# A change to a kernel

A Trainium2 kernel in Tile for eight cores. Each change is traced through the code before it is run; then its result is given, and at the end why.

## The inputs

From the reference program:

~~~python
kernel_name = 'mk_xattn_ffn_d1_seqx_r8_b32f87'
~~~

The reference program's inputs, by name, type and shape, before any split over the cores:

~~~text
x: bfloat16 [16, 128, 256]
ctx_2048: bfloat16 [16, 128, 256]
L0_xattn_time_decay: bfloat16 [256]
L0_xattn_time_first: bfloat16 [256]
L0_ffn_Wg: bfloat16 [16, 256]
L0_ffn_W1: bfloat16 [16, 176, 256]
L0_ffn_W3: bfloat16 [16, 176, 256]
L0_ffn_W2: bfloat16 [16, 256, 176]
L0_ffn_Ws1: bfloat16 [352, 256]
L0_ffn_Ws3: bfloat16 [352, 256]
L0_ffn_Ws2: bfloat16 [256, 352]
~~~

## The kernel

This version passes the check below.

~~~python
import concourse.bass as bass
import concourse.tile as tile
from concourse import mybir
from concourse.masks import make_identity
F32 = mybir.dt.float32
BF16 = mybir.dt.bfloat16
U32 = mybir.dt.uint32
ALU = mybir.AluOpType
ACT = mybir.ActivationFunctionType
AX = mybir.AxisListType
EIGHT = ("core_a", "core_b", "hbm")
GROUPS = [list(range(8))]
CLAMP = 2.0e17
def input_shard_spec():
    return {
        "x": (EIGHT, None, None),
        "ctx_2048": (EIGHT, None, None),
        "L0_ffn_W1": (EIGHT, None, None),
        "L0_ffn_W3": (EIGHT, None, None),
        "L0_ffn_W2": (EIGHT, None, None),
        "L0_ffn_Ws1": (EIGHT, None),
        "L0_ffn_Ws3": (EIGHT, None),
        "L0_ffn_Ws2": (None, EIGHT),
    }
def kernel(tc, ins, outs):
    nc = tc.nc
    with (
        tc.sbuf_pool(name="const", bufs=1) as const,
        tc.sbuf_pool(name="hp", bufs=8) as hp,
        tc.psum_pool(name="ph", bufs=2) as ph,
        tc.psum_pool(name="pm", bufs=2) as pm,
        tc.psum_pool(name="pacc", bufs=2) as pacc,
        tc.manual_schedule(),
    ):
        body(tc, nc, ins, outs[0], const, hp, ph, pm, pacc)
def body(tc, nc, ins, out, const, hp, ph, pm, pacc):
    V, S, G, T = nc.vector, nc.scalar, nc.gpsimd, nc.tensor
    x, ctx = ins["x"], ins["ctx_2048"]
    def sb(shape, dt, name):
        return const.tile(shape, dt, name=name)
    def sb2(shape, dt, name):
        return [const.tile(shape, dt, name=f"{name}{b}") for b in range(2)]
    xt = sb2([128, 256], BF16, "xt")
    ct = sb2([128, 256], BF16, "ct")
    wn = [sb([128, 3, 256], BF16, "w1n"), sb([128, 3, 256], BF16, "w3n")]
    wsn = [sb([44, 256], BF16, "ws1n"), sb([44, 256], BF16, "ws3n")]
    w2n = sb([128, 2, 396], BF16, "w2n")
    ws2 = sb([128, 2, 44], BF16, "ws2")
    tdf = sb([128, 2, 2], BF16, "tdf")
    wgn = sb([16, 256], BF16, "wgn")
    flat = [ins[n].rearrange("e i d -> (e i) d") for n in ("L0_ffn_W1", "L0_ffn_W3")]
    nc.sync.dma_start(out=xt[0][:], in_=x[0])
    nc.scalar.dma_start(out=xt[1][:], in_=x[1])
    for w, eng in ((0, nc.scalar), (1, nc.sync)):
        eng.dma_start(out=wn[w][:, 0:2, :], in_=flat[w][0:256].rearrange("(t p) d -> p t d", p=128))
    S.preload_act_table_set("natural_log_exp_and_others")
    with nc.allow_non_contiguous_dma("small vectors"):
        G.dma_start(out=tdf[:, 0, :], in_=ins["L0_xattn_time_decay"].rearrange("(h p) -> p h", p=128))
    nc.sync.dma_start(out=ct[0][:], in_=ctx[0])
    for w in range(2):
        nc.sync.dma_start(out=wn[w][0:96, 2, :], in_=flat[w][256:352])
    nc.sync.dma_start(out=wsn[0][:], in_=ins["L0_ffn_Ws1"][:])
    nc.sync.dma_start(out=wsn[1][:], in_=ins["L0_ffn_Ws3"][:])
    nc.sync.dma_start(out=ct[1][:], in_=ctx[1])
    nc.sync.dma_start(out=w2n[:, :, 0:176], in_=ins["L0_ffn_W2"][0].rearrange("(k p) i -> p k i", p=128))
    nc.sync.dma_start(out=w2n[:, :, 192:368], in_=ins["L0_ffn_W2"][1].rearrange("(k p) i -> p k i", p=128))
    wl = [sb([128, 512], BF16, "wl0"), sb([128, 512], BF16, "wl1"), sb([128, 560], BF16, "wl2")]
    w2l = [sb([128, 512], BF16, "w2l0"), sb([128, 256], BF16, "w2l1")]
    d2l = sb([12, 256], BF16, "d2l")
    g13 = [sb([128, 8, 512], BF16, "g13a"), sb([128, 8, 512], BF16, "g13b"), sb([128, 8, 560], BF16, "g13c")]
    g2 = [sb([128, 8, 512], BF16, "g2a"), sb([128, 8, 256], BF16, "g2b")]
    gd = sb([96, 256], BF16, "gd")
    every = [sb([128, 8, 256], BF16, "every0"), sb([128, 8, 256], BF16, "every1")]
    pieces = [(g13[0], wl[0]), (g13[1], wl[1]), (g13[2], wl[2]), (g2[0], w2l[0]), (g2[1], w2l[1]), (gd, d2l)]
    epst = sb([128, 1], F32, "epst")
    G.memset(epst[:], 1e-5)
    idf = sb([128, 128], F32, "idf")
    make_identity(nc, idf[:])
    idb = sb([128, 128], BF16, "idb")
    G.tensor_copy(idb[:], idf[:])
    with nc.allow_non_contiguous_dma("small vectors"):
        G.dma_start(out=tdf[:, 1, :], in_=ins["L0_xattn_time_first"].rearrange("(h p) -> p h", p=128))
        G.dma_start(out=ws2[:], in_=ins["L0_ffn_Ws2"].rearrange("(k p) i -> p k i", p=128))
    G.dma_start(out=wgn[:], in_=ins["L0_ffn_Wg"][:])
    with tc.collective(
        replica_groups=GROUPS, shared_outs=[p[0][:] for p in pieces] + [e[:] for e in every], sems=10
    ) as cc:
        rest(tc, nc, out, cc, locals())
def rest(tc, nc, out, cc, env):
    const, hp, ph, pm, pacc = (env[k] for k in ("const", "hp", "ph", "pm", "pacc"))
    V, S, G, T, sb, sb2 = (env[k] for k in ("V", "S", "G", "T", "sb", "sb2"))
    xt, ct, wn, wsn, w2n, ws2, tdf, wgn = (env[k] for k in ("xt", "ct", "wn", "wsn", "w2n", "ws2", "tdf", "wgn"))
    wl, w2l, d2l, g13, g2, gd, every, pieces = (env[k] for k in ("wl", "w2l", "d2l", "g13", "g2", "gd", "every", "pieces"))
    epst, idf, idb = (env[k] for k in ("epst", "idf", "idb"))
    neghalf = sb([128, 1], F32, "neghalf")
    G.memset(neghalf[:], -0.5)
    g8 = sb([128, 2, 8], F32, "g8")
    dl = sb2([128, 2, 128], F32, "dl")
    E = sb2([128, 2, 128], BF16, "E")
    A = sb2([128, 2, 128], F32, "A")
    B = sb2([128, 2, 128], F32, "B")
    for b in range(2):
        G.memset(dl[b][:, :, 0:1], 0.0)
        G.memset(E[b][:, :, 0:1], 1.0)
        G.memset(A[b][:, :, 0:1], 0.0)
        G.memset(B[b][:, :, 0:1], 0.0)
    G.memset(g8[:], -3.0e38)
    iota4 = sb([128, 16, 4], F32, "iota4")
    G.iota(iota4[:], pattern=[[1, 16], [0, 4]], base=0, channel_multiplier=0, allow_small_or_imprecise_dtypes=True)
    st = sb2([128, 6], F32, "st")
    mv = sb2([128, 2], F32, "mv")
    rs = sb2([128, 1], F32, "rs")
    kt = sb2([128, 256], F32, "kt")
    v = sb2([128, 2, 128], BF16, "v")
    wv = sb([128, 2], F32, "wv")
    nwv = sb([128, 2], F32, "nwv")
    uv = sb([128, 2], F32, "uv")
    kp = [None, None]
    vp = [None, None]
    wlv = [t[:, 0:512].rearrange("p (k w c) -> p k w c", k=2, w=2) for t in wl]
    wld = wl[2][:, 512:560].rearrange("p (k w c) -> p k w c", k=2, w=2)
    def rstd(b):
        S.activation(rs[b][:], mv[b][:, 1:2], ACT.Ln, bias=epst[:])
        S.activation(rs[b][:], rs[b][:], ACT.Exp, scale=-0.5)
    def centre(b):
        if b == 0:
            kp[0] = [pool.tile([128, 128], F32, name="kp", tag=t)[:] for pool, t in ((pacc, "acc"), (ph, "h1"))]
        else:
            both = pacc.tile([128, 2, 128], F32, name="kp", tag="acc")
            kp[1] = [both[:, h, :] for h in range(2)]
            V.tensor_scalar(kt[b][:], xt[b][:], mv[b][:, 0:1], rs[b][:], ALU.subtract, ALU.mult)
        for h in range(2):
            c = slice(h * 128, (h + 1) * 128)
            if b == 0:
                V.tensor_scalar(kt[b][:, c], xt[b][:, c], mv[b][:, 0:1], rs[b][:], ALU.subtract, ALU.mult)
            T.transpose(kp[b][h], kt[b][:, c], idf[:])
    def vtrans(b):
        vp[b] = pm.tile([128, 2, 128], BF16, name="vp", tag="m")
        for h in range(2):
            T.transpose(vp[b][:, h, :], ct[b][:, h * 128 : (h + 1) * 128], idb[:])
    pwa = ph.tile([128, 2, 2, 256], BF16, name="pwa", tag="h1")
    pwb = ph.tile([128, 2, 2, 140], BF16, name="pwb", tag="h3")
    def wtrans(t, w):
        for k in range(2):
            T.transpose(pwa[:, k, w, t * 128 : (t + 1) * 128], wn[w][:, t, k * 128 : (k + 1) * 128], idb[:])
    def wtrans2(w):
        for k in range(2):
            T.transpose(pwb[:, k, w, 0:96], wn[w][0:96, 2, k * 128 : (k + 1) * 128], idb[0:96, 0:96])
            T.transpose(pwb[:, k, w, 96:140], wsn[w][:, k * 128 : (k + 1) * 128], idb[0:44, 0:44])
    V.bn_stats(st[0][:], xt[0][:])
    V.bn_aggr(mv[0][:], st[0][:])
    rstd(0)
    S.activation(nwv[:], tdf[:, 0, :], ACT.Exp)
    V.bn_stats(st[1][:], xt[1][:])
    V.bn_aggr(mv[1][:], st[1][:])
    rstd(1)
    wtrans(0, 0)
    wtrans(0, 1)
    centre(0)
    V.tensor_scalar(wv[:], nwv[:], -1.0, None, ALU.mult)
    V.tensor_tensor(uv[:], tdf[:, 1, :], nwv[:], ALU.subtract)
    vtrans(0)
    S.copy(wlv[0], pwa[:, :, :, 0:128])
    centre(1)
    for w in range(2):
        wtrans(1, w)
    for w in range(2):
        wtrans2(w)
    vtrans(1)
    wgt = sb([128, 2, 16], BF16, "wgt")
    S.copy(v[0][:], vp[0][:])
    sent = [0]
    def send(n):
        for _ in range(n):
            i = sent[0]
            sent[0] += 1
            dst, src = pieces[i]
            pat = "R p f -> S p R f" if i < 5 else "R p f -> S (R p) f"
            inc = cc.remote_dma_broadcast_einops(dst[:], src[:], remote_sem=cc.sems[i], repeat=pat)
            cc.wait_inc(cc.sems[i], inc, acquire=[dst[:]])
    send(1)
    P = sb2([128, 2, 128], F32, "P")
    X1 = sb2([128, 2, 128], BF16, "X1")
    X2 = sb2([128, 2, 128], BF16, "X2")
    e2v = sb2([128, 2, 128], BF16, "e2v")
    Ev = sb2([128, 2, 128], F32, "Ev")
    D = sb2([128, 2, 128], F32, "D")
    y = sb2([128, 2, 128], F32, "y")
    yp = [None, None]
    x1 = sb2([128, 256], F32, "x1")
    xn = sb2([128, 256], F32, "xn")
    xnt = sb2([128, 2, 128], BF16, "xnt")
    xnl = sb2([128, 2, 128], BF16, "xnl")
    def wkv_max(b):
        for h in range(2):
            V.tensor_tensor_scan(P[b][:, h, :], kp[b][h], wv[:, h : h + 1].to_broadcast([128, 128]), -1.0e38, ALU.max, ALU.add)
        for h in range(2):
            V.tensor_tensor(dl[b][:, h, 1:], kp[b][h][:, 1:], P[b][:, h, :-1], ALU.subtract)
    def wkv_exp(b, which):
        for i in which:
            if i == 0:
                S.activation(X2[b][:], dl[b][:], ACT.Exp)
            elif i == 1:
                S.activation(X1[b][:], dl[b][:], ACT.Exp, scale=-1.0)
            else:
                for h in range(2):
                    S.activation(E[b][:, h, 1:], dl[b][:, h, 1:], ACT.Exp, bias=uv[:, h : h + 1])
    def wkv_min(b, eng):
        V.tensor_scalar(X2[b][:], X2[b][:], 1.0, None, ALU.min)
        V.tensor_scalar(X1[b][:], X1[b][:], 1.0, None, ALU.min)
        eng.tensor_tensor(e2v[b][:], X2[b][:], v[b][:], ALU.mult)
    def wkv_clamp(b, eng):
        eng.tensor_scalar(E[b][:, :, 1:], E[b][:, :, 1:], CLAMP, None, ALU.min)
    def wkv_scan(b, dst, add, halves=(0, 1)):
        for h in halves:
            V.tensor_tensor_scan(dst[b][:, h, 1:], X1[b][:, h, 0:127], add[b][:, h, 0:127], 0.0, ALU.mult, ALU.add)
    def wkv_den(b):
        for s in ((slice(0, 1), slice(1, 2)) if b == 0 else (slice(0, 2),)):
            V.tensor_tensor(D[b][:, s], B[b][:, s], E[b][:, s], ALU.add)
        G.tensor_tensor(Ev[b][:], E[b][:], v[b][:], ALU.mult)
        S.activation(D[b][:], D[b][:], ACT.Ln)
        S.activation(D[b][:], D[b][:], ACT.Exp, scale=-1.0)
    def wkv_y(b):
        for h in range(2):
            V.tensor_tensor(A[b][:, h], A[b][:, h], Ev[b][:, h], ALU.add)
        yp[b] = pacc.tile([128, 256], F32, name="yp", tag="acc") if b else pm.tile([128, 256], F32, name="yp", tag="m")
        T.matmul(yp[b][:], idb[:], xt[b][:], start=True, stop=False)
        for h in range(2):
            V.tensor_tensor(y[b][:, h], A[b][:, h], D[b][:, h], ALU.mult)
            T.matmul(yp[b][:, h * 128 : (h + 1) * 128], y[b][:, h, :], idf[:], is_transpose=True, start=False, stop=(h == 1))
    st2 = sb2([128, 2, 6], F32, "st2")
    def ln2_sums(b):
        for h in range(2):
            V.bn_stats(st2[b][:, h], yp[b][:, h * 128 : (h + 1) * 128])
    def ln2_rstd(b):
        V.bn_aggr(mv[b][:], st2[b][:])
        if b == 0:
            S.activation(rs[b][:], mv[b][:, 1:2], ACT.Ln, bias=epst[:])
            S.activation(rs[b][:], rs[b][:], ACT.Exp, scale=-0.5)
        else:
            G.tensor_scalar(rs[b][:], mv[b][:, 1:2], 1e-5, None, ALU.add)
            G.tensor_tensor(rs[b][:], rs[b][:], neghalf[:], ALU.pow)
    xp = [None, None]
    diag = sb([128, 128], F32, "diag")
    def ln2_centre(h):
        c = slice(h * 128, (h + 1) * 128)
        V.tensor_scalar(xn[0][:, c], yp[0][:, c], mv[0][:, 0:1], None, ALU.subtract)
    def ln2_turn(h):
        xp[0] = xp[0] or [pool.tile([128, 128], F32, name="xp", tag=t) for pool, t in ((pm, "m"), (pacc, "acc"))]
        T.matmul(xp[0][h][:], xn[0][:, h * 128 : (h + 1) * 128], diag[:], start=True, stop=True)
    def ln2_v(b, h):
        c = slice(h * 128, (h + 1) * 128)
        V.tensor_scalar(xn[b][:, c], yp[b][:, c], mv[b][:, 0:1], rs[b][:], ALU.subtract, ALU.mult)
    def ln2_t(b, h):
        if h == 0:
            xp[b] = pm.tile([128, 2, 128], F32, name="xp", tag="m")
        T.transpose(xp[b][:, h, :], xn[b][:, h * 128 : (h + 1) * 128], idf[:])
    def keep(b):
        S.copy(x1[b][:], yp[b][:])
    def fill(n):
        for _ in range(n):
            T.matmul(warm[:], idb[:], wl[0][:, 0:256], start=True, stop=True)
    G.tensor_copy(
        w2n[:, :, 0:384].rearrange("p k (g c) -> p k g c", c=192)[:, :, :, 176:192],
        ws2[:, :, 0:32].rearrange("p k (g c) -> p k g c", c=16),
    )
    G.tensor_copy(w2n[:, :, 384:396], ws2[:, :, 32:44])
    pw2 = ph.tile([128, 4, 256], BF16, name="pw2", tag="h3")
    for t in range(4):
        n = 128 if t < 3 else 12
        for k in range(2):
            T.transpose(pw2[0:n, t, k * 128 : (k + 1) * 128], w2n[:, k, t * 128 : t * 128 + n], idb[:])
    pg = ph.tile([128, 2, 16], BF16, name="pg", tag="h1")
    for k in range(2):
        T.transpose(pg[:, k, :], wgn[:, k * 128 : (k + 1) * 128], idb[0:16, 0:16])
    warm = pacc.tile([128, 256], F32, name="warm", tag="acc")
    wkv_max(0)
    wkv_exp(0, (0, 1, 2))
    wkv_max(1)
    fill(5)
    wkv_exp(1, (0, 2))
    S.copy(wlv[1][:, :, :, 0:48], pwa[:, :, :, 128:176])
    S.copy(wlv[1][:, :, :, 64:128], pwa[:, :, :, 176:240])
    wkv_min(0, V)
    wkv_scan(0, B, X2, (0,))
    wkv_clamp(0, V)
    wkv_scan(0, B, X2, (1,))
    wkv_den(0)
    wkv_scan(0, A, e2v)
    wkv_exp(1, (1,))
    S.copy(v[1][:], vp[1][:])
    S.copy(wlv[1][:, :, :, 48:64], pwb[:, :, :, 96:112])
    wkv_y(0)
    fill(9)
    S.copy(wlv[2][:, :, :, 0:16], pwa[:, :, :, 240:256])
    S.copy(wlv[2][:, :, :, 16:112], pwb[:, :, :, 0:96])
    S.copy(wlv[2][:, :, :, 112:128], pwb[:, :, :, 112:128])
    S.copy(wld, pwb[:, :, :, 128:140])
    wkv_clamp(1, G)
    send(1)
    wkv_min(1, G)
    S.copy(wgt[:], pg[:])
    S.copy(w2l[1][:], pw2[:, 2, :])
    wkv_scan(1, B, X2, (0,))
    ln2_sums(0)
    ln2_rstd(0)
    S.mul(diag[:], idf[:], rs[0][:])
    wkv_scan(1, B, X2, (1,))
    send(1)
    ln2_centre(0)
    wkv_den(1)
    ln2_centre(1)
    S.preload_act_table_set("silu_and_others")
    for h in range(2):
        ln2_turn(h)
    wkv_scan(1, A, e2v, (0,))
    V.tensor_copy(d2l[:], pw2[0:12, 3, :])
    for h in range(2):
        V.tensor_copy(xnt[0][:, h], xp[0][h][:])
    V.tensor_copy(w2l[0][:], pw2[:, 0:2, :].rearrange("p t c -> p (t c)"))
    send(3)
    wkv_scan(1, A, e2v, (1,))
    CB = [[sb([128, 8, 128], BF16, f"CB{b}{e}") for e in range(3)] for b in range(2)]
    for b in range(2):
        G.memset(CB[b][1][32:64], 1.0)
    cdram = nc.dram_tensor("cdram", [2, 2, 8, 128], BF16)
    cT = sb2([16, 128], BF16, "cT")
    cb = sb2([128, 16], BF16, "cb")
    def logits(b):
        lp = pacc.tile([128, 16], F32, name="lp", tag="acc")
        for i, part in enumerate((xnt[b], xnl[b])):
            for k in range(2):
                T.matmul(lp[:], part[:, k, :], wgt[:, k, :], start=(i + k == 0), stop=(i + k == 2))
        return lp
    def gate(b, lp):
        t = lambda shape, dt, name: const.tile(shape, dt, name=f"{name}{b}")
        g4 = lambda ap: ap.rearrange("p (g c) -> p g c", c=4)
        V.tensor_reduce(g8[:, b, 0:4], g4(lp[:]), AX.X, ALU.max)
        yield
        m8 = t([128, 8], F32, "m8")
        V.max(m8[:], g8[:, b])
        yield
        nb = t([128, 1], F32, "nb")
        V.tensor_scalar(nb[:], m8[:, 0:1], -0.5, None, ALU.mult)
        i8 = t([128, 8], U32, "i8")
        V.max_index(i8[:], m8[:], g8[:, b])
        yield
        th = t([128, 16], F32, "th")
        S.activation(th[:], lp[:], ACT.Tanh, bias=nb[:], scale=0.5)
        yield
        oh = t([128, 4, 2], F32, "oh")
        V.tensor_tensor(oh[:], iota4[:, 0:4, 0:2], i8[:, 0:2].unsqueeze(1).to_broadcast([128, 4, 2]), ALU.not_equal)
        yield
        gm = t([128, 4], F32, "gm")
        V.tensor_reduce(gm[:], oh[:], AX.X, ALU.min)
        den = t([128, 16], F32, "den")
        V.tensor_scalar(den[:], th[:], -1.0, 1.0, ALU.mult, ALU.add)
        yield
        ml = t([128, 16], F32, "ml")
        V.scalar_tensor_tensor(g4(ml[:]), gm[:].unsqueeze(2).to_broadcast([128, 4, 4]), -1.0e30, g4(lp[:]), ALU.mult, ALU.add)
        V.reciprocal(den[:], den[:])
        yield
        m8b = t([128, 8], F32, "m8b")
        V.max(m8b[:], ml[:])
        ex = t([128, 16], F32, "ex")
        sm = t([128, 1], F32, "sm")
        V.scalar_tensor_tensor(ex[:], th[:], 1.0, den[:], ALU.add, ALU.mult, accum_out=sm[:])
        yield
        i8b = t([128, 8], U32, "i8b")
        V.max_index(i8b[:], m8b[:], ml[:])
        V.reciprocal(sm[:], sm[:])
        yield
        ohb = t([128, 16, 4], F32, "ohb")
        V.tensor_tensor(ohb[:], iota4[:], i8b[:, 0:4].unsqueeze(1).to_broadcast([128, 16, 4]), ALU.is_equal)
        yield
        sel = t([128, 16], F32, "sel")
        V.tensor_reduce(sel[:], ohb[:], AX.X, ALU.add)
        yield
        V.scalar_tensor_tensor(cb[b][:], ex[:], sm[:], sel[:], ALU.mult, ALU.mult)
        yield
    cp = [None, None]
    def turn(b):
        cp[b] = pm.tile([16, 128], BF16, name="cp", tag="m")
        T.transpose(cp[b][:], cb[b][:], idb[:])
    def spread(b):
        S.copy(cT[b][:], cp[b][:])
        nc.sync.dma_start(out=cdram[b].rearrange("e r t -> r e t"), in_=cT[b][:])
    def cast(b, t):
        for lo, hi, e in (((0, 128, 0),), ((0, 48, 0), (64, 128, 1)), ((0, 112, 1),))[t]:
            nc.sync.dma_start(
                out=CB[b][t][lo:hi].rearrange("p r t -> p (r t)"),
                in_=cdram[b, e].rearrange("r t -> (r t)").partition_broadcast(hi - lo),
            )
    gd13 = sb([128, 2, 2, 96], BF16, "gd13")
    H = sb2([128, 24, 128], BF16, "H")
    groups = [(j, q) for j in range(3) for q in range(2)] + [(3, 0)]
    HD = sb([96, 2, 128], BF16, "HD")
    pp = {}
    def mm1(b, gi, between=None):
        j, q = groups[gi]
        pp[b, gi] = [ph.tile([128, 4, 128], F32, name=f"p{w}", tag=("h1", "h3")[w]) for w in range(2)]
        for w in range(2):
            if w and between is not None:
                between()
            first = (b, gi, w) == (0, 0, 0)
            ik = [(i, k) for i in range(4) for k in range(2)]
            if first:
                ik.sort(key=lambda t: t[1])
            for n, (i, k) in enumerate(ik):
                lhs = g13[j][:, q * 4 + i, (k * 2 + w) * 128 : (k * 2 + w + 1) * 128]
                start, stop = (n == 0, n == 7) if first else (k == 0, k == 1)
                T.matmul(pp[b, gi][w][:, i, :], lhs, xnt[b][:, k, :], start=start, stop=stop)
    def mmd():
        pp["d"] = [ph.tile([96, 2, 128], F32, name=f"pd{w}", tag=("h1", "h3")[w]) for w in range(2)]
        for w in range(2):
            for b in range(2):
                for k in range(2):
                    T.matmul(pp["d"][w][:, b, :], gd13[:, k, w, :], xnt[b][:, k, :], start=(k == 0), stop=(k == 1))
    ss = {}
    def sil(*key, via_act=False, between=None):
        p1, p3 = pp.pop(key if len(key) > 1 else key[0])
        s = hp.tile(list(p1.shape), BF16, name="s", tag="sd" if key[0] == "d" else "s")[:]
        S.activation(s, p1[:], ACT.Silu)
        if between is not None:
            between()
        p3 = p3[:]
        if via_act:
            t = hp.tile(list(p3.shape), BF16, name="h3s", tag="h3d" if key[0] == "d" else "h3s")[:]
            S.copy(t, p3)
            p3 = t
        ss[key] = s, p3
    def h3(*key, eng=None):
        dst = HD[:] if key[0] == "d" else H[key[0]][:, key[1] * 4 : key[1] * 4 + 4, :]
        (eng or V).tensor_tensor(dst, *ss.pop(key), ALU.mult)
    def scale(b, gi, eng):
        j, q = groups[gi]
        hi = (128, 128, 112)[j]
        hh = H[b][0:hi, gi * 4 : gi * 4 + 4, :]
        eng.tensor_tensor(hh, hh, CB[b][j][0:hi, q * 4 : q * 4 + 4, :], ALU.mult)
    acc = {}
    def stage2(b, gi, d0=0, d1=256, first=None, last_=None):
        first = gi == 0 if first is None else first
        last_ = gi == 6 if last_ is None else last_
        j, q = groups[gi]
        n = 4 if j < 3 else 1
        if (b, d0) not in acc:
            pool, tag = (pm, "m") if d0 else (pacc, "acc")
            acc[b, d0] = pool.tile([128, d1 - d0], F32, name="acc", tag=tag)
        for i in range(n):
            r = q * 4 + i
            lhs = HD[:, b, :] if j == 3 else H[b][:, gi * 4 + i, :]
            rhs = gd[:, d0:d1] if j == 3 else (
                g2[0][:, r, j * 256 + d0 : j * 256 + d1] if j < 2 else g2[1][:, r, d0:d1])
            T.matmul(acc[b, d0][:], lhs, rhs, start=(first and i == 0), stop=(last_ and i == n - 1))
    adds = []
    osb = sb2([128, 256], BF16, "osb")
    ov = out.rearrange("(r b) t d -> b t r d", b=2)
    def share(i, b, d0, d1):
        adds.append(V.tensor_tensor(osb[b][:, d0:d1], acc[b, d0][:], x1[b][:, d0:d1], ALU.add))
        dst = every[b][:, :, d0:d1]
        inc = cc.remote_dma_broadcast_einops(dst, osb[b][:, d0:d1], remote_sem=cc.sems[6 + i], repeat="R p f -> S p R f")
        cc.wait_inc(cc.sems[6 + i], inc, acquire=[dst])
    def store(b, eng=nc.sync, r0=0, r1=8):
        return eng.dma_start(out=ov[b][:, r0:r1], in_=every[b][:, r0:r1])
    step = lambda g, n: [next(g, None) for _ in range(n)]
    mm1(0, 0)
    sil(0, 0, via_act=True)
    mm1(0, 1)
    wkv_y(1)
    for h in range(2):
        V.tensor_tensor(xnl[0][:, h], xp[0][h][:], xnt[0][:, h], ALU.subtract)
    g0 = gate(0, logits(0))
    sil(0, 1, via_act=True)
    ln2_sums(1)
    ln2_rstd(1)
    h3(0, 0, eng=G)
    step(g0, 1)
    mm1(0, 2)
    step(g0, 1)
    h3(0, 1)
    step(g0, 1)
    sil(0, 2, via_act=True, between=lambda: step(g0, 1))
    keep(0)
    step(g0, 2)
    for h in range(2):
        ln2_v(1, h)
    step(g0, 2)
    mm1(0, 3)
    sil(0, 3, via_act=True)
    G.tensor_copy(
        gd13[:].rearrange("p k w (r c) -> p (k w) r c", c=12),
        g13[2][:, :, 512:560].rearrange("p r (a c) -> p a r c", c=12),
    )
    h3(0, 2, eng=G)
    h3(0, 3, eng=G)
    def early():
        ln2_t(1, 0)
        ln2_t(1, 1)
    mm1(0, 4, between=early)
    V.tensor_copy(xnt[1][:], xp[1][:])
    step(g0, 1)
    V.tensor_tensor(xnl[1][:], xp[1][:], xnt[1][:], ALU.subtract)
    step(g0, 3)
    sil(0, 4, via_act=True)
    lp1 = []
    mm1(0, 5, between=lambda: lp1.append(logits(1)))
    turn(0)
    g1 = gate(1, lp1[0])
    step(g1, 3)
    def late():
        step(g1, 1)
        spread(0)
        cast(0, 0)
    sil(0, 5, via_act=True, between=late)
    h3(0, 5, eng=G)
    step(g1, 1)
    h3(0, 4)
    step(g1, 7)
    mm1(1, 0)
    sil(1, 0, via_act=True)
    h3(1, 0, eng=G)
    mm1(1, 1)
    sil(1, 1, via_act=True)
    mm1(1, 2, between=lambda: turn(1))
    spread(1)
    cast(0, 2)
    cast(0, 1)
    for t in (0, 2, 1):
        cast(1, t)
    h3(1, 1)
    sil(1, 2, via_act=True)
    mm1(1, 3)
    h3(1, 2)
    scale(0, 0, V)
    scale(0, 1, V)
    sil(1, 3, via_act=True)
    mmd()
    scale(0, 5, G)
    h3(1, 3)
    sil("d", via_act=True)
    mm1(1, 4)
    h3("d")
    sil(1, 4, via_act=True)
    scale(0, 4, V)
    h3(1, 4)
    scale(0, 2, V)
    scale(0, 3, V)
    for gi in (0, 1, 6, 4, 5, 2, 3):
        stage2(0, gi, last_=gi == 3)
    mm1(1, 5)
    keep(1)
    sil(1, 5)
    scale(1, 0, V)
    scale(1, 1, V)
    scale(1, 4, G)
    share(0, 0, 0, 256)
    store(0, r1=1)
    scale(1, 2, V)
    scale(1, 3, V)
    h3(1, 5)
    scale(1, 5, V)
    order = (0, 1, 6, 4, 2, 3, 5)
    for i, (d0, d1) in enumerate(((0, 160), (160, 208), (208, 256))):
        for gi in order:
            stage2(1, gi, d0, d1, first=gi == order[0], last_=gi == order[-1])
        share(1 + i, 1, d0, d1)
    late = store(0, eng=S, r0=1)
    tc.add_manual_dep(
        late.ins,
        adds[-2].ins.name,
        mybir.DependencyInfo(mybir.DependencyClass.Sync, mybir.DependencyReason.DATA),
        reason="the last exchange goes first",
    )
    store(1)
~~~

## The check

Each version is built for the chip and then run in the instruction-level simulator with its race detector on. The run must end, and the outputs must be finite and agree with the reference within bounds. A version can fail by a data race, a semaphore race, a deadlock, NaN or inf, wrong values, a read of memory that it has not written, or a refusal by the build. The simulator fills memory that was never written with NaN and refuses most reads of bytes that still belong to an earlier tile. Tile gives a tile its slot at its first write; tiles of one tag take their slots in the order in which the code first writes them, while other ready work may be reordered; a deadlock over slots is found when the kernel is built.

## Change 1, to the kernel above

~~~diff
--- before.py
+++ after.py
@@ -99,14 +99,6 @@
     E = sb2([128, 2, 128], BF16, "E")
     A = sb2([128, 2, 128], F32, "A")
     B = sb2([128, 2, 128], F32, "B")
-    for b in range(2):
-        G.memset(dl[b][:, :, 0:1], 0.0)
-        G.memset(E[b][:, :, 0:1], 1.0)
-        G.memset(A[b][:, :, 0:1], 0.0)
-        G.memset(B[b][:, :, 0:1], 0.0)
-    G.memset(g8[:], -3.0e38)
-    iota4 = sb([128, 16, 4], F32, "iota4")
-    G.iota(iota4[:], pattern=[[1, 16], [0, 4]], base=0, channel_multiplier=0, allow_small_or_imprecise_dtypes=True)
     st = sb2([128, 6], F32, "st")
     mv = sb2([128, 2], F32, "mv")
     rs = sb2([128, 1], F32, "rs")
@@ -128,7 +120,7 @@
         else:
             both = pacc.tile([128, 2, 128], F32, name="kp", tag="acc")
             kp[1] = [both[:, h, :] for h in range(2)]
-            V.tensor_scalar(kt[b][:], xt[b][:], mv[b][:, 0:1], rs[b][:], ALU.subtract, ALU.mult)
+            G.tensor_scalar(kt[b][:], xt[b][:], mv[b][:, 0:1], rs[b][:], ALU.subtract, ALU.mult)
         for h in range(2):
             c = slice(h * 128, (h + 1) * 128)
             if b == 0:
@@ -162,6 +154,14 @@
     vtrans(0)
     S.copy(wlv[0], pwa[:, :, :, 0:128])
     centre(1)
+    for b in range(2):
+        G.memset(dl[b][:, :, 0:1], 0.0)
+        G.memset(E[b][:, :, 0:1], 1.0)
+        G.memset(A[b][:, :, 0:1], 0.0)
+        G.memset(B[b][:, :, 0:1], 0.0)
+    G.memset(g8[:], -3.0e38)
+    iota4 = sb([128, 16, 4], F32, "iota4")
+    G.iota(iota4[:], pattern=[[1, 16], [0, 4]], base=0, channel_multiplier=0, allow_small_or_imprecise_dtypes=True)
     for w in range(2):
         wtrans(1, w)
     for w in range(2):
@@ -194,6 +194,7 @@
     def wkv_max(b):
         for h in range(2):
             V.tensor_tensor_scan(P[b][:, h, :], kp[b][h], wv[:, h : h + 1].to_broadcast([128, 128]), -1.0e38, ALU.max, ALU.add)
+    def wkv_diff(b):
         for h in range(2):
             V.tensor_tensor(dl[b][:, h, 1:], kp[b][h][:, 1:], P[b][:, h, :-1], ALU.subtract)
     def wkv_exp(b, which):
@@ -275,48 +276,49 @@
         T.transpose(pg[:, k, :], wgn[:, k * 128 : (k + 1) * 128], idb[0:16, 0:16])
     warm = pacc.tile([128, 256], F32, name="warm", tag="acc")
     wkv_max(0)
+    wkv_diff(0)
     wkv_exp(0, (0, 1, 2))
     wkv_max(1)
-    fill(5)
-    wkv_exp(1, (0, 2))
+    fill(3)
     S.copy(wlv[1][:, :, :, 0:48], pwa[:, :, :, 128:176])
     S.copy(wlv[1][:, :, :, 64:128], pwa[:, :, :, 176:240])
+    S.copy(wlv[1][:, :, :, 48:64], pwb[:, :, :, 96:112])
     wkv_min(0, V)
     wkv_scan(0, B, X2, (0,))
     wkv_clamp(0, V)
     wkv_scan(0, B, X2, (1,))
     wkv_den(0)
     wkv_scan(0, A, e2v)
-    wkv_exp(1, (1,))
     S.copy(v[1][:], vp[1][:])
-    S.copy(wlv[1][:, :, :, 48:64], pwb[:, :, :, 96:112])
-    wkv_y(0)
-    fill(9)
     S.copy(wlv[2][:, :, :, 0:16], pwa[:, :, :, 240:256])
     S.copy(wlv[2][:, :, :, 16:112], pwb[:, :, :, 0:96])
-    S.copy(wlv[2][:, :, :, 112:128], pwb[:, :, :, 112:128])
-    S.copy(wld, pwb[:, :, :, 128:140])
-    wkv_clamp(1, G)
     send(1)
+    wkv_y(0)
+    fill(7)
+    wkv_diff(1)
+    wkv_exp(1, (0, 1))
     wkv_min(1, G)
-    S.copy(wgt[:], pg[:])
-    S.copy(w2l[1][:], pw2[:, 2, :])
-    wkv_scan(1, B, X2, (0,))
     ln2_sums(0)
     ln2_rstd(0)
     S.mul(diag[:], idf[:], rs[0][:])
-    wkv_scan(1, B, X2, (1,))
+    wkv_exp(1, (2,))
+    S.copy(wlv[2][:, :, :, 112:128], pwb[:, :, :, 112:128])
+    S.copy(wld, pwb[:, :, :, 128:140])
+    S.copy(wgt[:], pg[:])
+    S.copy(w2l[1][:], pw2[:, 2, :])
+    wkv_clamp(1, G)
+    ln2_centre(0)
+    ln2_centre(1)
+    wkv_scan(1, B, X2)
     send(1)
-    ln2_centre(0)
     wkv_den(1)
-    ln2_centre(1)
     S.preload_act_table_set("silu_and_others")
     for h in range(2):
         ln2_turn(h)
-    wkv_scan(1, A, e2v, (0,))
-    V.tensor_copy(d2l[:], pw2[0:12, 3, :])
     for h in range(2):
         V.tensor_copy(xnt[0][:, h], xp[0][h][:])
+    V.tensor_copy(d2l[:], pw2[0:12, 3, :])
+    wkv_scan(1, A, e2v, (0,))
     V.tensor_copy(w2l[0][:], pw2[:, 0:2, :].rearrange("p t c -> p (t c)"))
     send(3)
     wkv_scan(1, A, e2v, (1,))
~~~

### Trace

1. Hunks in order, no judgement.
   - Hunk 1 deletes the `G.memset` block for dl, E, A, B, the g8 memset and the iota4 tile with its `G.iota`.
   - Hunk 2 moves the kt[1] `tensor_scalar` in `centre(1)` from V to G; operands are xt[1], mv[1], rs[1], all SBUF.
   - Hunk 3 puts the hunk 1 block after `centre(1)`.
   - Hunk 4 splits `wkv_diff` out of `wkv_max`; it reads kp (PSUM) and P, and writes dl.
   - Hunk 5 reorders the middle section: fills become 3 and 7 (tag acc, bank of warm); `wkv_diff(1)`, `wkv_exp(1, …)`, the wlv, wld, wgt and w2l copies, the sends, `ln2_centre`, `wkv_clamp(1, G)`, the B scan and the d2l copy all move.

2. Is anything from the deleted block read before it is written in its new place? The first reader of dl[0] column 0 is `S.activation(X2[b][:], dl[b][:], ACT.Exp)` in `wkv_exp(0, …)`, traced well after `centre(1)`. E column 0 is first read in `wkv_den(0)`, as are columns 0 of B; A column 0 is first read by `wkv_scan(0, A, …)`'s successor `wkv_y`, and the scans write only `1:`. B[…, 0:127] is not an operand of the scan; `add` is X2 or e2v. g8 is read by `V.max` inside `gate`, and its memset precedes the reduce into `0:4`. iota4 is still a local of `rest`, bound before `gate` runs. Each read follows its writer, and Tile adds the cross-engine waits.

3. Is kt[1] legal on G? xt[1] is BF16 SBUF, kt[1] F32 SBUF, and both `[128, 1]` scalars are F32 SBUF. No operand is in PSUM; the Trainium skill's PSUM page forbids GpSimd only there. The skill does not say that pointer scalars are refused on this engine. The reader is `T.transpose(kp[b][h], kt[b][:, c], idf[:])`, a tracked dependency.

4. Can G now block itself? G takes kt[1], which needs mv[1] from V and rs[1] from S. On S, `rstd(1)` precedes `S.copy(wlv[0], …)` and every exponential. S later waits on G's memset of dl[0], but rs[1] needs nothing from that memset. G waits for S, then S for G's later work: a chain with no return edge.

5. Are all differences still taken? `wkv_max(0)` is followed by `wkv_diff(0)`. `wkv_max(1)` writes P[1] both halves; `wkv_diff(1)` comes after `wkv_y(0)` and `fill(7)`, before `wkv_exp(1, (0, 1))`. P[1] has its own const tile and nobody rewrites it. So dl[1] is complete before both exponentials and before `wkv_exp(1, (2,))`.

6. kp[1] stays alive longer: does tag acc (2 slots) choke? First writes in order are kp[0][0], the pair for kp[1], warm, then xp[0][1] in `ln2_turn(1)`, then yp[1].
   - Slot a: kp[0][0], freed by `wkv_diff(0)`; warm takes it at `fill(3)`.
   - Slot b: kp[1], freed by `wkv_diff(1)`; xp[0][1] takes it.
   - yp[1] needs warm freed, and `fill(7)` is the last use of warm.

   T reaches `fill(3)` needing only V's `wkv_diff(0)`, and V reaches `wkv_diff(1)` needing no acc tile in between. V passes `wkv_y(0)` first, which waits on S and G for D and Ev, not on yp; `ln2_sums(0)` comes after the diff. No cycle.

7. Tag m: vp[0], vp[1], yp[0], xp[0][0]. yp[0] takes the slot freed by `S.copy(v[0][:], vp[0][:])`. xp[0][0] needs the slot of vp[1], freed by `S.copy(v[1][:], vp[1][:])`, traced before `wkv_y(0)`. Closed.

8. Tags h1 and h3. h1 receives pwa, kp[0][1], pg; kp[0][1] ends at `wkv_diff(0)`, pwa at the `wlv[2][:, :, :, 0:16]` copy. If pg had to take the slot of pwa, would S be stuck? S before that copy needs `wkv_den(0)` inputs, kp[1], vp[1] and pwb transposes. T issues all of those before pg in its queue, so S gets through. h3 holds pwb and pw2 in two slots; `mm1(0, 0)` waits for the last pwb reader, the `wld` copy, which lies before the third send.

9. Are the send sources whole? Piece 1 (wl[1]): columns 0:48, 64:128 and 48:64 are all copied before the second `send(1)`. Piece 2 (wl[2]): 0:16 and 16:112 early, 112:128 and wld before the third `send(1)`. The last `send(3)` takes w2l[0], w2l[1], d2l; `S.copy(w2l[1][:], pw2[:, 2, :])`, `V.tensor_copy(d2l[:], …)` and the w2l[0] copy all stand above it. Total is still 1+1+1+3 = 6, with sems 0 to 5 in the same order on each core.

10. Batch 1 arithmetic order. X2 and X1 come from `wkv_exp(1, (0, 1))`, then `wkv_min(1, G)` caps both and forms e2v from v[1], copied earlier. E[1] comes from `wkv_exp(1, (2,))`, and `wkv_clamp(1, G)` stands before `wkv_den(1)`, so the cap is in D and Ev. `wkv_scan(1, B, X2)` with default halves (0, 1) replaces the two single calls. The A scan keeps both halves around `send(3)`.

11. Could an ACT function meet the wrong table? Ln and Exp of `ln2_rstd(0)`, `wkv_exp(1, …)` and `wkv_den(1)` are all traced before `S.preload_act_table_set("silu_and_others")`. Copies and `S.mul` between them are cheap functions that the ScalarE page puts in every set.

12. diag and centring. `S.mul(diag[:], idf[:], rs[0][:])` follows `ln2_rstd(0)`; both `ln2_centre` calls precede `ln2_turn`, and xnt[0] is copied after it. mv[1] and rs[1], now read by G, are rewritten only in `ln2_rstd(1)`, after `mm1(0, 1)`, with a tracked write-after-read.

13. Weighing. The riskiest new access is V reading kp[1] in PSUM late, past the warm fills; the slot order of step 6 closes it, since xp[0][1] must wait for `wkv_diff(1)`. The operand form of kt[1] on G is the residual risk, together with slot behaviour not fully visible. No certain fault was met, so the forecast is that the version passes.

Verdict before the run: it passes the check (chance of passing: 89 in 100).

### Result

The version passed the check.

## Why change 1 passed

A near version was refused by the build:

~~~text
ValueError: I-301 (InstTensorTensor): ins[0], tensor 'kp_217', is in PSUM, which the Pool engine (nc.gpsimd) cannot read or write, and the compiler refuses it. Issue this instruction on nc.vector or nc.scalar, or give it a tensor in SBUF
~~~

From that version to this one:

~~~diff
--- before.py
+++ after.py
@@ -120,5 +120,5 @@
         else:
             both = pacc.tile([128, 2, 128], F32, name="kp", tag="acc")
-            kp[1] = [both[:, h, :] for h in range(2)] + [both]
+            kp[1] = [both[:, h, :] for h in range(2)]
             G.tensor_scalar(kt[b][:], xt[b][:], mv[b][:, 0:1], rs[b][:], ALU.subtract, ALU.mult)
         for h in range(2):
@@ -195,7 +195,5 @@
         for h in range(2):
             V.tensor_tensor_scan(P[b][:, h, :], kp[b][h], wv[:, h : h + 1].to_broadcast([128, 128]), -1.0e38, ALU.max, ALU.add)
-        if b:
-            G.tensor_tensor(dl[1][:, :, 1:], kp[1][2][:, :, 1:], P[1][:, :, :-1], ALU.subtract)
-            return
+    def wkv_diff(b):
         for h in range(2):
             V.tensor_tensor(dl[b][:, h, 1:], kp[b][h][:, 1:], P[b][:, h, :-1], ALU.subtract)
@@ -279,10 +277,11 @@
     warm = pacc.tile([128, 256], F32, name="warm", tag="acc")
     wkv_max(0)
+    wkv_diff(0)
     wkv_exp(0, (0, 1, 2))
     wkv_max(1)
-    fill(5)
-    wkv_exp(1, (0, 2))
+    fill(3)
     S.copy(wlv[1][:, :, :, 0:48], pwa[:, :, :, 128:176])
     S.copy(wlv[1][:, :, :, 64:128], pwa[:, :, :, 176:240])
+    S.copy(wlv[1][:, :, :, 48:64], pwb[:, :, :, 96:112])
     wkv_min(0, V)
     wkv_scan(0, B, X2, (0,))
@@ -291,25 +290,25 @@
     wkv_den(0)
     wkv_scan(0, A, e2v)
-    wkv_exp(1, (1,))
     S.copy(v[1][:], vp[1][:])
-    S.copy(wlv[1][:, :, :, 48:64], pwb[:, :, :, 96:112])
-    wkv_y(0)
-    fill(9)
     S.copy(wlv[2][:, :, :, 0:16], pwa[:, :, :, 240:256])
     S.copy(wlv[2][:, :, :, 16:112], pwb[:, :, :, 0:96])
-    S.copy(wlv[2][:, :, :, 112:128], pwb[:, :, :, 112:128])
-    S.copy(wld, pwb[:, :, :, 128:140])
-    wkv_clamp(1, G)
     send(1)
+    wkv_y(0)
+    fill(7)
+    wkv_diff(1)
+    wkv_exp(1, (0, 1))
     wkv_min(1, G)
-    S.copy(wgt[:], pg[:])
-    S.copy(w2l[1][:], pw2[:, 2, :])
     ln2_sums(0)
     ln2_rstd(0)
     S.mul(diag[:], idf[:], rs[0][:])
-    wkv_scan(1, B, X2, (0,))
+    wkv_exp(1, (2,))
+    S.copy(wlv[2][:, :, :, 112:128], pwb[:, :, :, 112:128])
+    S.copy(wld, pwb[:, :, :, 128:140])
+    S.copy(wgt[:], pg[:])
+    S.copy(w2l[1][:], pw2[:, 2, :])
+    wkv_clamp(1, G)
     ln2_centre(0)
     ln2_centre(1)
-    wkv_scan(1, B, X2, (1,))
+    wkv_scan(1, B, X2)
     send(1)
     wkv_den(1)
~~~

The easiest break was batch 1's difference, whose operand `kp[1]` lives in PSUM (`pacc.tile`). The change moves work to `G`, so the question is whether any moved instruction gives `G` a PSUM operand. None does. `wkv_diff` keeps `V.tensor_tensor(dl[b][:, h, 1:], kp[b][h][:, 1:], P[b][:, h, :-1], ALU.subtract)` on the Vector engine. The one instruction moved to `G`, `G.tensor_scalar(kt[b][:], xt[b][:], mv[b][:, 0:1], rs[b][:], ...)`, has only SBUF operands.

The near version had `G.tensor_tensor(dl[1][:, :, 1:], kp[1][2][:, :, 1:], ...)`, with `kp[1][2]` being `both`. The message names `ins[0]`, tensor `kp_217`, in PSUM on the Pool engine, and `kp[1][2]` is the first input of that line. Hunks 1 and 2 remove it and its extra list entry. The rule comes from the message, and the Trainium skill's PSUM page states it too: GpSimd cannot read or write PSUM.

The later place of the difference is safe because `wkv_diff(1)` still precedes `wkv_exp(1, (0, 1))`, and `kp[1]` keeps its slot until that read. The pass shows this for the simulator; a chip was not run.

The trace in hindsight. The forecast was right. Step 3 decided it: no `G` operand in PSUM; step 13 notes that V reads `kp[1]`.

Step 4 is false in "every exponential": the Exp in `rstd(0)` and the Exp that writes `nwv` stand before `rstd(1)`. Those of `wkv_exp` do come after it, which is what the step needs.

Step 6 is false in "needing only V's `wkv_diff(0)`": `fill` also reads `wl[0]`, written by `S.copy(wlv[0], ...)`, and the `pw2` transposes queued before it need `w2n` from `G`.

Step 8 is false in "T issues all of those" for the inputs of `wkv_den(0)`: `B[0]` and `E[0]` come from V, S and G. The transposes into `kp[1]`, `vp[1]` and `pwb` do stand before `pg` in T's queue. S needs `kp[1]` there through V, whose `wkv_max(1)` stands before `wkv_den(0)`.

Steps 6 and 13 guess which slot `xp[0][1]` takes; warm's could be free. No cycle follows from these. The pass settles the doubts over kt[1]'s form on `G` and over a slot deadlock.

To carry over. When elementwise work moves between the Vector engine and GpSimd, trace every operand to its pool: a tile from a PSUM pool must stay on the Vector or Scalar engine.
